# Rescheduling of the late query pieces (normalise, transpose, evacuate, project) at the start of each attention phase, across the Scalar, Vector and Tensor engines

A Trainium2 kernel in raw Bass, reviewed for correctness before it was run.

## The reference

~~~python
import numpy as np
import jax
import jax.numpy as jnp
def _softmax(x, axis=-1):
    return jax.nn.softmax(x, axis=axis)
def _gelu(x):
    return jax.nn.gelu(x, approximate=True)
def _silu(x):
    return jax.nn.silu(x)
def _sigmoid(x):
    return jax.nn.sigmoid(x)
def _layernorm(x, axis=-1, eps=1e-05):
    m = jnp.mean(x, axis=axis, keepdims=True)
    v = jnp.var(x, axis=axis, keepdims=True)
    return (x - m) / jnp.sqrt(v + eps)
def _scatter_add(tgt, idx, src, axis=0):
    return tgt.at[idx].add(src)
def _segment_sum(src, seg, n):
    return jax.ops.segment_sum(src, seg, n)
kernel_name = 'mk_flamingo_gated_d2_seqx_r8_f9cc7d'
def setup_inputs(seed: int=0):
    np.random.seed(seed)
    _w = jnp.asarray
    def _rec_inputs():
        import jax
        import jax.numpy as jnp
        _rk = jax.random.key(seed)
        x = 7.22e-05 + 1 * jax.random.normal(jax.random.fold_in(_rk, 1), (16, 64, 128), jnp.float32)
        _lenS = 64 - jax.random.randint(jax.random.fold_in(_rk, 7), (16,), 0, max(1, 64 // 4) + 1, jnp.int32)
        _lenS2 = 64 - jax.random.randint(jax.random.fold_in(_rk, 8), (16,), 0, max(1, 64 // 4) + 1, jnp.int32)
        _ctx_1024P = jax.random.normal(jax.random.fold_in(_rk, 11), (16, 16, 128), jnp.float32)
        _ctx_1024c = jax.random.dirichlet(jax.random.fold_in(_rk, 511), 0.3 * jnp.ones((16,), jnp.float32), (16, 64))
        _ctx_1024t = jnp.einsum('bsk,bkd->bsd', _ctx_1024c, _ctx_1024P)
        _ctx_1024t = _ctx_1024t * jax.lax.rsqrt(jnp.mean(jnp.square(_ctx_1024t)) + 1e-12) * 0.953939
        ctx_1024 = 4.13588e-05 + 0.999923 * (_ctx_1024t + 0.3 * jax.random.normal(jax.random.fold_in(_rk, 611), (16, 64, 128), jnp.float32))
        fside_1xSxS2_0 = 0.000675642 + 1.00031 * jax.random.normal(jax.random.fold_in(_rk, 12), (1, 64, 64), jnp.float32)
        _validS = jnp.arange(64)[None, :] < _lenS[:, None]
        _validS2 = jnp.arange(64)[None, :] < _lenS2[:, None]
        _causal = jnp.tril(jnp.ones((64, 64), dtype=bool))
        mask_BxS2_bk0 = jnp.logical_not(jnp.broadcast_to(_validS2[:, :], (16, 64)))
        _g = jax.random.normal(jax.random.fold_in(_rk, 9001), (2, 2), jnp.float32)
        _g = jnp.sign(_g) * jnp.maximum(jnp.abs(_g), 1.0) + (_g == 0) * 1.0
        g_xattn = _g[0]
        g_ffn = _g[1]
        return (x, ctx_1024, fside_1xSxS2_0, mask_BxS2_bk0, g_xattn, g_ffn)
    x, ctx_1024, fside_1xSxS2_0, mask_BxS2_bk0, g_xattn, g_ffn = _rec_inputs()
    def _L0_xattn_setup():
        import jax, jax.numpy as jnp
        import numpy as np
        D_MODEL = 128
        NUM_HEADS = 16
        D_K = D_MODEL // NUM_HEADS
        key = jax.random.key(seed)
        ks = jax.random.split(key, 8)
        B, S, D = (4, 256, D_MODEL)
        scale = 1.0 / np.sqrt(D)
        return {'query': jax.random.normal(ks[0], (B, S, D), dtype=jnp.float32), 'key': jax.random.normal(ks[1], (B, S, D), dtype=jnp.float32), 'value': jax.random.normal(ks[2], (B, S, D), dtype=jnp.float32), 'Wq': jax.random.normal(ks[3], (D, D), dtype=jnp.float32) * scale, 'bq': jnp.zeros((D,), dtype=jnp.float32), 'Wk': jax.random.normal(ks[4], (D, D), dtype=jnp.float32) * scale, 'bk': jnp.zeros((D,), dtype=jnp.float32), 'Wv': jax.random.normal(ks[5], (D, D), dtype=jnp.float32) * scale, 'bv': jnp.zeros((D,), dtype=jnp.float32), 'Wo': jax.random.normal(ks[6], (D, D), dtype=jnp.float32) * scale, 'bo': jnp.zeros((D,), dtype=jnp.float32)}
    _L0_xattn_all = _L0_xattn_setup()
    _L0_xattn_in = {k: v for k, v in _L0_xattn_all.items() if k in ('Wq', 'bq', 'Wk', 'bk', 'Wv', 'bv', 'Wo', 'bo')}
    del _L0_xattn_all
    def _L0_ffn_setup():
        import jax, jax.numpy as jnp
        import numpy as np
        B, S, H, F, E = (1, 256, 128, 256, 8)
        def _swiglu(x, wg, wu, wd):
            return jax.nn.silu(x @ wg.T) * (x @ wu.T) @ wd.T
        key = jax.random.key(seed)
        ks = jax.random.split(key, 8)
        sc = 1.0 / np.sqrt(H)
        scf = 1.0 / np.sqrt(F)
        return {'hidden_states': jax.random.normal(ks[0], (B, S, H), jnp.float32), 'gate_w': jax.random.normal(ks[1], (E, H), jnp.float32) * sc, 'shared_gate': jax.random.normal(ks[2], (F, H), jnp.float32) * sc, 'shared_up': jax.random.normal(ks[3], (F, H), jnp.float32) * sc, 'shared_down': jax.random.normal(ks[4], (H, F), jnp.float32) * scf, 'r_gate': jax.random.normal(ks[5], (E, F, H), jnp.float32) * sc, 'r_up': jax.random.normal(ks[6], (E, F, H), jnp.float32) * sc, 'r_down': jax.random.normal(ks[7], (E, H, F), jnp.float32) * scf}
    _L0_ffn_all = _L0_ffn_setup()
    _L0_ffn_in = {k: v for k, v in _L0_ffn_all.items() if k in ('gate_w', 'shared_gate', 'shared_up', 'shared_down', 'r_gate', 'r_up', 'r_down')}
    del _L0_ffn_all
    def _L1_xattn_setup():
        import jax, jax.numpy as jnp
        import numpy as np
        EMBED_DIM = 128
        NUM_HEADS = 16
        HEAD_DIM = EMBED_DIM // NUM_HEADS
        SCALING = float(HEAD_DIM * 1.0) ** (-0.5)
        NEG_INF = float(np.finfo(np.float32).min)
        key = jax.random.key(seed)
        ks = jax.random.split(key, 8)
        B, T, S, E = (2, 256, 256, EMBED_DIM)
        return {'query': jax.random.normal(ks[0], (B, T, E), jnp.float32), 'key': jax.random.normal(ks[1], (B, S, E), jnp.float32), 'value': jax.random.normal(ks[2], (B, S, E), jnp.float32), 'attn_bias': jax.random.normal(ks[3], (1, T, S), jnp.float32), 'key_padding_mask': jax.random.randint(ks[4], (B, S), 0, 2).astype(bool), 'in_proj_w': jax.random.normal(ks[5], (3 * E, E), jnp.float32) * E ** (-0.5), 'in_proj_b': jnp.zeros((3 * E,), jnp.float32), 'out_proj_w': jax.random.normal(ks[6], (E, E), jnp.float32) * E ** (-0.5), 'out_proj_b': jnp.zeros((E,), jnp.float32)}
    _L1_xattn_all = _L1_xattn_setup()
    _L1_xattn_in = {k: v for k, v in _L1_xattn_all.items() if k in ('in_proj_w', 'in_proj_b', 'out_proj_w', 'out_proj_b')}
    del _L1_xattn_all
    def _L1_ffn_setup():
        import jax, jax.numpy as jnp
        import numpy as np
        D_MODEL, D_FF, NUM_EXPERTS, RANK, TOP_K = (128, 512, 8, 16, 2)
        B, S = (8, 256)
        def _expert_ffn(h, wi_w, wo_w, A, Bm):
            inter = jnp.einsum('bsd,fd->bsf', h, wi_w)
            lora = jnp.einsum('bsr,fr->bsf', jnp.einsum('bsd,rd->bsr', h, A), Bm)
            inter = jax.nn.relu(inter + lora)
            return jnp.einsum('bsf,df->bsd', inter, wo_w)
        key = jax.random.key(seed)
        ks = jax.random.split(key, 8)
        hidden_states = jax.random.normal(ks[0], (B, S, D_MODEL), dtype=jnp.float32)
        wi_w = jax.random.normal(ks[1], (D_FF, D_MODEL), dtype=jnp.float32) * (1.0 / np.sqrt(D_MODEL))
        wo_w = jax.random.normal(ks[2], (D_MODEL, D_FF), dtype=jnp.float32) * (1.0 / np.sqrt(D_FF))
        lora_As = jax.random.uniform(ks[3], (NUM_EXPERTS, RANK, D_MODEL), dtype=jnp.float32, minval=-1.0, maxval=1.0) / np.sqrt(D_MODEL)
        lora_Bs = jax.random.normal(ks[4], (NUM_EXPERTS, D_FF, RANK), dtype=jnp.float32) * 0.02
        top_k_indices = jnp.arange(TOP_K, dtype=jnp.int32)
        top_k_values = jax.random.uniform(ks[5], (TOP_K,), dtype=jnp.float32)
        return {'hidden_states': hidden_states, 'wi_w': wi_w, 'wo_w': wo_w, 'lora_As': lora_As, 'lora_Bs': lora_Bs, 'top_k_indices': top_k_indices, 'top_k_values': top_k_values}
    _L1_ffn_all = _L1_ffn_setup()
    _L1_ffn_in = {k: v for k, v in _L1_ffn_all.items() if k in ('wi_w', 'wo_w', 'lora_As', 'lora_Bs', 'top_k_indices', 'top_k_values')}
    del _L1_ffn_all
    return {'x': x, 'ctx_1024': ctx_1024, 'fside_1xSxS2_0': fside_1xSxS2_0, 'mask_BxS2_bk0': mask_BxS2_bk0, 'g_xattn': g_xattn, 'g_ffn': g_ffn, 'L0_xattn_Wq': _L0_xattn_in['Wq'], 'L0_xattn_bq': _L0_xattn_in['bq'], 'L0_xattn_Wk': _L0_xattn_in['Wk'], 'L0_xattn_bk': _L0_xattn_in['bk'], 'L0_xattn_Wv': _L0_xattn_in['Wv'], 'L0_xattn_bv': _L0_xattn_in['bv'], 'L0_xattn_Wo': _L0_xattn_in['Wo'], 'L0_xattn_bo': _L0_xattn_in['bo'], 'L0_ffn_gate_w': _L0_ffn_in['gate_w'], 'L0_ffn_shared_gate': _L0_ffn_in['shared_gate'], 'L0_ffn_shared_up': _L0_ffn_in['shared_up'], 'L0_ffn_shared_down': _L0_ffn_in['shared_down'], 'L0_ffn_r_gate': _L0_ffn_in['r_gate'], 'L0_ffn_r_up': _L0_ffn_in['r_up'], 'L0_ffn_r_down': _L0_ffn_in['r_down'], 'L1_xattn_in_proj_w': _L1_xattn_in['in_proj_w'], 'L1_xattn_in_proj_b': _L1_xattn_in['in_proj_b'], 'L1_xattn_out_proj_w': _L1_xattn_in['out_proj_w'], 'L1_xattn_out_proj_b': _L1_xattn_in['out_proj_b'], 'L1_ffn_wi_w': _L1_ffn_in['wi_w'], 'L1_ffn_wo_w': _L1_ffn_in['wo_w'], 'L1_ffn_lora_As': _L1_ffn_in['lora_As'], 'L1_ffn_lora_Bs': _L1_ffn_in['lora_Bs'], 'L1_ffn_top_k_indices': _L1_ffn_in['top_k_indices'], 'L1_ffn_top_k_values': _L1_ffn_in['top_k_values']}
def reference(x, ctx_1024, fside_1xSxS2_0, mask_BxS2_bk0, g_xattn, g_ffn, L0_xattn_Wq, L0_xattn_bq, L0_xattn_Wk, L0_xattn_bk, L0_xattn_Wv, L0_xattn_bv, L0_xattn_Wo, L0_xattn_bo, L0_ffn_gate_w, L0_ffn_shared_gate, L0_ffn_shared_up, L0_ffn_shared_down, L0_ffn_r_gate, L0_ffn_r_up, L0_ffn_r_down, L1_xattn_in_proj_w, L1_xattn_in_proj_b, L1_xattn_out_proj_w, L1_xattn_out_proj_b, L1_ffn_wi_w, L1_ffn_wo_w, L1_ffn_lora_As, L1_ffn_lora_Bs, L1_ffn_top_k_indices, L1_ffn_top_k_values):
    import jax
    import jax.numpy as jnp
    def _L0_xattn_ref(query, key, value, Wq, bq, Wk, bk, Wv, bv, Wo, bo):
        import jax, jax.numpy as jnp
        import numpy as np
        D_MODEL = 128
        NUM_HEADS = 16
        D_K = D_MODEL // NUM_HEADS
        B, S, D = query.shape
        H, dk = (NUM_HEADS, D_K)
        def proj(x, W, b):
            y = jnp.einsum('bsd,ed->bse', x, W) + b
            return y.reshape(B, -1, H, dk).transpose(0, 2, 1, 3)
        Q = proj(query, Wq, bq)
        K = proj(key, Wk, bk)
        V = proj(value, Wv, bv)
        scores = jnp.einsum('bhqd,bhkd->bhqk', Q, K) / np.sqrt(dk).astype(jnp.float32)
        attn = jax.nn.softmax(scores, axis=-1)
        out = jnp.einsum('bhqk,bhkd->bhqd', attn, V)
        out = out.transpose(0, 2, 1, 3).reshape(B, -1, D)
        return jnp.einsum('bsd,ed->bse', out, Wo) + bo
    def _L0_ffn_ref(hidden_states, gate_w, shared_gate, shared_up, shared_down, r_gate, r_up, r_down):
        import jax, jax.numpy as jnp
        import numpy as np
        B, S, H, F, E = (1, 256, 128, 256, 8)
        def _swiglu(x, wg, wu, wd):
            return jax.nn.silu(x @ wg.T) * (x @ wu.T) @ wd.T
        b, s, h = hidden_states.shape
        x = hidden_states.reshape(-1, h)
        shared_out = _swiglu(x, shared_gate, shared_up, shared_down)
        logits = x @ gate_w.T
        top_id = jnp.argmax(logits, axis=-1)
        score = jax.nn.sigmoid(jnp.max(logits, axis=-1))
        xs = x * score[:, None]
        def body(acc, ws):
            wg, wu, wd, e = ws
            xe = jnp.where((top_id == e)[:, None], xs, 0.0)
            return (acc + _swiglu(xe, wg, wu, wd), None)
        acc0 = jnp.zeros_like(x)
        routed_out, _ = jax.lax.scan(body, acc0, (r_gate, r_up, r_down, jnp.arange(E)))
        return (shared_out + routed_out).reshape(b, s, h)
    def _L1_xattn_ref(query, key, value, attn_bias, key_padding_mask, in_proj_w, in_proj_b, out_proj_w, out_proj_b):
        import jax, jax.numpy as jnp
        import numpy as np
        EMBED_DIM = 128
        NUM_HEADS = 16
        HEAD_DIM = EMBED_DIM // NUM_HEADS
        SCALING = float(HEAD_DIM * 1.0) ** (-0.5)
        NEG_INF = float(np.finfo(np.float32).min)
        B, T, E = query.shape
        S = key.shape[1]
        H, D = (NUM_HEADS, HEAD_DIM)
        w_q, w_k, w_v = (in_proj_w[:E], in_proj_w[E:2 * E], in_proj_w[2 * E:])
        b_q, b_k, b_v = (in_proj_b[:E], in_proj_b[E:2 * E], in_proj_b[2 * E:])
        q = (query @ w_q.T + b_q).reshape(B, T, H, D)
        k = (key @ w_k.T + b_k).reshape(B, S, H, D)
        v = (value @ w_v.T + b_v).reshape(B, S, H, D)
        scores = jnp.einsum('bthd,bshd->bhts', q * SCALING, k)
        scores = scores + attn_bias[None]
        scores = jnp.where(key_padding_mask[:, None, None, :], NEG_INF, scores)
        attn = jax.nn.softmax(scores, axis=-1)
        out = jnp.einsum('bhts,bshd->bthd', attn, v).reshape(B, T, E)
        return out @ out_proj_w.T + out_proj_b
    def _L1_ffn_ref(hidden_states, wi_w, wo_w, lora_As, lora_Bs, top_k_indices, top_k_values):
        import jax, jax.numpy as jnp
        import numpy as np
        D_MODEL, D_FF, NUM_EXPERTS, RANK, TOP_K = (128, 512, 8, 16, 2)
        B, S = (8, 256)
        def _expert_ffn(h, wi_w, wo_w, A, Bm):
            inter = jnp.einsum('bsd,fd->bsf', h, wi_w)
            lora = jnp.einsum('bsr,fr->bsf', jnp.einsum('bsd,rd->bsr', h, A), Bm)
            inter = jax.nn.relu(inter + lora)
            return jnp.einsum('bsf,df->bsd', inter, wo_w)
        out = jnp.zeros_like(hidden_states)
        for k in range(top_k_values.shape[0]):
            A = jnp.take(lora_As, top_k_indices[k], axis=0)
            Bm = jnp.take(lora_Bs, top_k_indices[k], axis=0)
            out = out + top_k_values[k] * _expert_ffn(hidden_states, wi_w, wo_w, A, Bm)
        return out
    x = x + jnp.tanh(g_xattn[0]) * _L0_xattn_ref(_layernorm(x, axis=-1), ctx_1024, ctx_1024, L0_xattn_Wq, L0_xattn_bq, L0_xattn_Wk, L0_xattn_bk, L0_xattn_Wv, L0_xattn_bv, L0_xattn_Wo, L0_xattn_bo)
    x = x + jnp.tanh(g_ffn[0]) * _L0_ffn_ref(_layernorm(x, axis=-1), L0_ffn_gate_w, L0_ffn_shared_gate, L0_ffn_shared_up, L0_ffn_shared_down, L0_ffn_r_gate, L0_ffn_r_up, L0_ffn_r_down)
    x = x + jnp.tanh(g_xattn[1]) * _L1_xattn_ref(_layernorm(x, axis=-1), ctx_1024, ctx_1024, fside_1xSxS2_0, mask_BxS2_bk0, L1_xattn_in_proj_w, L1_xattn_in_proj_b, L1_xattn_out_proj_w, L1_xattn_out_proj_b)
    x = x + jnp.tanh(g_ffn[1]) * _L1_ffn_ref(_layernorm(x, axis=-1), L1_ffn_wi_w, L1_ffn_wo_w, L1_ffn_lora_As, L1_ffn_lora_Bs, L1_ffn_top_k_indices, L1_ffn_top_k_values)
    return x
_drawn_inputs = setup_inputs
def setup_inputs(seed=0):
    import zlib
    import numpy as np
    out = dict(_drawn_inputs(seed))
    spreads = {'g_ffn': (-1.0, 0.2),
     'L0_xattn_bq': (0.0, 0.1),
     'L0_xattn_bk': (0.0, 0.8),
     'L0_xattn_bv': (0.0, 0.1),
     'L0_xattn_bo': (0.0, 0.1),
     'L1_xattn_in_proj_b': (0.0, 0.1),
     'L1_xattn_out_proj_b': (0.0, 0.1)}
    factors = {'L1_ffn_lora_As': 3.47, 'L1_ffn_lora_Bs': 3.47, 'L1_ffn_top_k_values': 8.0}
    for name, (base, spread) in spreads.items():
        noise = np.random.default_rng([zlib.crc32(name.encode()), seed]).standard_normal(out[name].shape)
        drawn = base * np.exp(spread * noise) if base else spread * noise
        out[name] = jnp.asarray(drawn.astype(out[name].dtype))
    for name, factor in factors.items():
        out[name] = (out[name] * factor).astype(out[name].dtype)
    return out
~~~

## The kernel before

This version passed the check below.

Parts that the change does not touch are left out, as marked.

~~~python
from contextlib import ExitStack
import concourse.bass as bass
from concourse import mybir
F32 = mybir.dt.float32
BF16 = mybir.dt.bfloat16
U32 = mybir.dt.uint32
I32 = mybir.dt.int32
ALU = mybir.AluOpType
ACT = mybir.ActivationFunctionType
AX = mybir.AxisListType
B, S, D = 16, 64, 128
H, DK = 16, 8
T = B * S
P = 128
TILES = T // P
CH = 2
TPC = TILES // CH
TC = T // CH
PIECES = 4
TPP = TILES // PIECES
PAIRS = B // 2
UNITS = PAIRS * 2
HH = H // 2
HP = H // 2
E, F = 8, 256
SLOT_TILES = TILES + E - 1
ROW_TILES = E * TILES + SLOT_TILES - TILES
GROUPS = [(0, 4), (4, 8)]
ROW = D + 4
F1 = 512
FB1 = F1 // P
RANK, TOPK = 16, 2
SCALE = DK ** -0.5
EPS = 1e-5
NEG = -3.4028234663852886e38
WK, WV, BK, BV, BQ = 0, D, 2 * D, 2 * D + 1, 2 * D + 2
WQ, WO, WGATE = 2 * D + 3, 3 * D + 3, 4 * D + 3
ATT_COLS = 4 * D + 3 + E
ID, ONESX, W8, THR, TRI8, JT = 0, 128, 192, 200, 208, 272
HM = JT + 16
REG, JP = HM + H // 2, HM + H // 2 + E
CONST_COLS = JP + 16
BO0, BO1, GATES, TOPV = 0, D, 2 * D, 2 * D + 4
ROW_COLS = 2 * D + 4 + TOPK
# ... lines 45 to 49 left out
def build(nc, x_in, ctx_in, att0, att1, consts, constb, rows, shared, rgu, rdn, ffn1, lora, topi,
          bias, mask, tok_ids, empty_in, out):
    with ExitStack() as ctx:
        def sb(name, shape, dt=F32):
            return ctx.enter_context(nc.sbuf_tensor(name, shape, dt))
        def sem(name):
            return ctx.enter_context(nc.semaphore(name))
        bank = [ctx.enter_context(nc.psum_tensor(f"bank{i}", [P, 512], F32)) for i in range(8)]
        xs_dram = nc.dram_tensor("sorted_rows", [ROW_TILES * P, ROW], F32).ap()
        y_dram = nc.dram_tensor("routed_rows", [T, D], F32).ap()
# ... lines 60 to 86 left out
        KT = sb("KT", [P, T])
        QT = sb("QT", [P, 2, T])
# ... lines 89 to 99 left out
        PT = big[:, :].rearrange("p (a t) -> p a t", a=HP)
        hsT = big[:, 0:2 * T].rearrange("p (f t) -> p f t", f=2)
        XS = big[:, 2 * T:2 * T + SLOT_TILES * ROW].rearrange("p (j c) -> p j c", c=ROW)
# ... lines 103 to 140 left out
        tri, ones_bf = cstb[:, 0:P], cstb[:, P:2 * P]
        d_att0, d_att1, d_cst, d_row = map(sem, ("d_att0", "d_att1", "d_cst", "d_row"))
        d_ctx, d_x = [sem(f"d_ctx{c}") for c in range(CH)], [sem(f"d_x{c}") for c in range(CH)]
        d_sh, d_rgu, d_rdn, d_f1, d_bm, d_top, d_lora = map(
# ... lines 145 to 150 left out
        v_chain, a_chain, g_chain = sem("v_chain"), sem("a_chain"), sem("g_chain")
        s_tg, s_bvb, s_ob, s_bo, s_xb = map(sem, ("s_tg", "s_bvb", "s_ob", "s_bo", "s_xb"))
        s_kp, s_kt, s_vp, s_ve, s_qp, s_qt = map(sem, ("s_kp", "s_kt", "s_vp", "s_ve", "s_qp", "s_qt"))
        s_ve_, s_pow, s_nmr, s_xnv, s_xna, s_xT, s_xnT = map(
# ... lines 155 to 165 left out
        XT_BANK = [(2, 3, 4, 5), (7,) * 4, (2, 3, 6, 7), (7,) * 4]
        K_BANK, V_BANK = [(0, 1), (0, 1)], [(6, 7), (0, 1)]
        Q_BANK = XT_BANK[0::2]
        OB_BANK = (7, 2)
        SH_BANKS = [(0, 1), (3, 5), (0, 1), (6, 7)]
        SD_BANK = (3, 5)
        W = (11, 0, 0, 0, 20, 4, 4, 6)
        DN_BANK = (6, 7, 0, 1)
        LG_BANK = (2, 4)
        ACT_HEADS = 3
# ... lines 176 to 188 left out
        def _(sp):
            for c in range(CH):
                sp.dma_start(ctxT[:, cols(c)], ctx_in[:, cols(c)]).then_inc(d_ctx[c], 16)
                sp.dma_start(xr[0][:, tiles(c), :], x_in.rearrange("(i p) d -> p i d", p=P)[:, tiles(c), :])\
                    .then_inc(d_x[c], 16)
            sp.dma_start(row[:, :], bass.AP(rows.tensor, rows.offset, [[0, P], [1, ROW_COLS]])).then_inc(d_row, 16)
            sp.dma_start(tki[:, :], topi).then_inc(d_top, 16)
            sp.dma_start(empty[:, :], empty_in).then_inc(d_empty, 16)
# ... lines 197 to 238 left out
        def _(pool):
# ... lines 240 to 295 left out
            for u in range(UNITS + 5):
                if u < UNITS:
                    U = UNITS + u
                    pool.wait_ge(s_mx, u + 1)
                    pool.wait_ge(s_exp, U - 1)
                    pool.tensor_tensor(Sx[:, u % 2, :].rearrange("p (h k) -> p h k", h=HH),
                                       Sa[:, u % 2, :].rearrange("p (h k) -> p h k", h=HH),
                                       last_bcast(mx[:, u % 4, :], S), ALU.subtract).then_inc(s_sub, 1)
                if u in (0, 2):
                    residual_base(1, u // 2)
                if u in (9, 13, 17, 20):
                    rstd_of(3, (9, 13, 17, 20).index(u))
        @block.scalar
        def _(act):
            act.dma_start(cst[:, :], consts).then_inc(d_cst, 16)
            act.dma_start(wat[0][:, :], att0).then_inc(d_att0, 16)
            act.dma_start(cstb[:, :].bitcast(mybir.dt.uint16), constb).then_inc(d_cst, 16)
            act.wait_ge(s_zb, 1)
            act.activation(tg[:, :], zb[:, 0:4], ACT.Tanh)
            def k_evac(layer, c):
                act.wait_ge(s_kp, CH * layer + c + 1)
                if layer == 1 and c == 0:
                    act.wait_ge(s_kx0, HH - ACT_HEADS)
                    act.wait_ge(s_kx1, 2 * HH)
                act.activation(KT[:, cols(c)], bank[K_BANK[layer][c]][:, :], ACT.Identity,
                               bias=wat[layer][:, BK:BK + 1]).then_inc(s_kt, 1)
            def normalise(q, a):
                act.wait_ge(s_nmr, stat_count(q, a))
                for i in range(a * TPP + (q + 1) % 2, (a + 1) * TPP):
                    ins = act.activation(xn[:, i, :], xres[q][:, i, :], ACT.Identity,
                                         bias=nmr[:, i:i + 1], scale=rstd[:, i:i + 1])
                ins.then_inc(s_xna, 1)
            def xnT_evac(q, a):
                act.wait_ge(s_xT, PIECES * q + a + 1)
                act.activation(xnT[:, cols(a, TPP * P)], bank[XT_BANK[q][a]][:, 0:TPP * P], ACT.Copy).then_inc(s_xnT, 1)
            def shared_tanh(n):
                act.wait_ge(s_shp, n + 1)
                if n >= 2:
                    act.wait_ge(s_shh, n - 1)
                act.activation(tnh[:, n % 2, :], bank[SH_BANKS[n][0]][:, :], ACT.Tanh, scale=0.5).then_inc(s_sht, 1)
            def score_tanh(g):
                w = slice(*GROUPS[g])
                act.wait_ge(s_lmax, g + 1)
                act.activation(th[:, w], lmax[:, w], ACT.Tanh, scale=0.5).then_inc(s_th, 1)
            def relu1(s):
                act.wait_ge(s_z, s + 1)
                if s >= 2:
                    act.wait_ge(s_h1, s - 1)
                act.activation(r1[:, s % 2, :], bank[2 * (s % 3) + 1][:, :], ACT.Relu).then_inc(s_r1, 1)
            def attention(layer):
                for u in range(UNITS + 1):
                    U = UNITS * layer + u
                    if u < UNITS:
                        act.wait_ge(s_sub, U + 1)
                        if U >= 3:
                            act.wait_ge(s_T, U - 2)
                        act.activation(Pe[:, u % 3, :], Sx[:, u % 2, :], ACT.Exp).then_inc(s_exp, 1)
                    if u >= 1:
                        w = u - 1
                        act.wait_ge(s_T, U)
                        act.activation(PT[:, 4 * (w % 2):4 * (w % 2) + 4, cols(w // 2, P)],
                                       bank3(2 + w % 2, 4), ACT.Copy).then_inc(s_pt, 1)
                    q = 2 * layer + 1
                    if u == 0 and layer == 0:
                        normalise(0, 3)
                    if u == 1:
                        for a in (2, 3):
                            xnT_evac(2 * layer, a)
                    if u == 11:
                        normalise(q, 0)
                    if u == 14:
                        xnT_evac(q, 0)
                    if u == 15:
                        normalise(q, 1)
                xnT_evac(q, 1)
                if layer == 0:
                    shared_tanh(0)
                    normalise(q, 2)
                    score_tanh(0)
                    xnT_evac(q, 2)
                    shared_tanh(1)
                    normalise(q, 3)
                    xnT_evac(q, 3)
                    score_tanh(1)
                    shared_tanh(2)
                    shared_tanh(3)
                else:
                    relu1(0)
                    normalise(q, 2)
                    relu1(1)
                    xnT_evac(q, 2)
                    normalise(q, 3)
                    xnT_evac(q, 3)
            act.wait_ge(d_att0, 16)
            k_evac(0, 0)
            for a in (0, 1):
                normalise(0, a)
            xnT_evac(0, 0)
            act.wait_ge(d_cst, 32)
            act.wait_ge(s_kt, 1)
            w = cols(0, TPP * P)
            for h in range(HH - ACT_HEADS, HH):
                act.activation(Kx[:, h, w], KT[:, w], ACT.Copy, scale=cst[:, HM + h:HM + h + 1]).then_inc(s_kxa, 1)
            xnT_evac(0, 1)
            k_evac(0, 1)
            act.wait_ge(d_row, 16)
            act.activation(tg[:, :], row[:, GATES:GATES + 4], ACT.Tanh).then_inc(s_tg, 1)
            normalise(0, 2)
            attention(0)
            for c in range(CH):
                k_evac(1, c)
            for j in range(SLOT_TILES + 2):
                if j < SLOT_TILES:
                    act.wait_ge(s_t1, j + 1)
                    if j >= 2:
                        act.wait_ge(s_gu, j - 1)
                    act.activation(xsT[:, j % 2, :], bank[j % 2][:, 0:P], ACT.Copy).then_inc(s_xsT, 1)
                if 1 <= j <= SLOT_TILES:
                    w = j - 1
                    act.wait_ge(s_gu, w + 1)
                    act.wait_ge(s_shh, 4)
                    if w >= 2:
                        act.wait_ge(s_rh, w - 1)
                    act.activation(tnh[:, w % 2, 0:F], bank[2 + w % 2][:, 0:F], ACT.Tanh, scale=0.5).then_inc(s_rt, 1)
                if j >= 2:
                    w = j - 2
                    act.wait_ge(s_t2, w + 1)
                    if w >= 2:
                        act.wait_ge(s_y, w - 1)
                    act.activation(hrT[:, w % 2, :], bank[4 + w % 2][:, 0:F], ACT.Copy).then_inc(s_hT, 1)
            for a in range(PIECES):
                normalise(2, a)
                if 1 <= a <= 2:
                    xnT_evac(2, a - 1)
            attention(1)
            for s in range(2, CH * FB1):
                relu1(s)
        @block.vector
        def _(dve):
            links = [0]
            def link(ins):
                links[0] += 1
                ins.then_inc(v_chain, 1)
                dve.wait_ge(v_chain, links[0])
            def stats(q, a):
                w = range(a * TPP, (a + 1) * TPP)
                for i in w:
# ... lines 443 to 449 left out
            def mean_rstd(q, a):
                dve.wait_ge(s_pow, stat_count(q, a))
                w = piece(a)
                dve.scalar_tensor_tensor(out=nmr[:, w], in0=mv[:, w, 0], scalar=-1.0,
                                         in1=rstd[:, w], op0=ALU.mult, op1=ALU.mult).then_inc(s_nmr, 1)
            def normalise(q, a):
                mean_rstd(q, a)
                i = a * TPP
                dve.tensor_scalar(xn[:, i, :], xres[q][:, i, :], mv[:, i, 0:1], rstd[:, i:i + 1],
                                  ALU.subtract, ALU.mult).then_inc(s_xnv, 1)
            def bias_cols(layer):
                dve.tensor_scalar(bvb[:, :], ident, 0.0, wat[layer][:, BV:BV + 1], ALU.mult, ALU.add).then_inc(s_bvb, 1)
            def bias_out(layer):
                dve.wait_ge(s_ob, layer + 1)
                link(dve.tensor_tensor(bo[:, :], bank[OB_BANK[layer]][:, 0:D], row[:, (BO0, BO1)[layer]:(BO0, BO1)[layer] + D],
# ... lines 465 to 481 left out
            def unit(layer, u):
                U = UNITS * layer + u
# ... lines 484 to 492 left out
                    sa = Sa[:, u % 2, :].rearrange("p (h k) -> p h k", h=HH)
                    if u >= 2:
                        dve.wait_ge(s_sub, U - 1)
                    dve.tensor_tensor(sa, ps, mid_bcast(bm[:, u // 2, :], HH), ALU.add).then_inc(s_add, 1)
                    dve.wait_ge(s_add, u + 1)
                    dve.tensor_reduce(mx[:, u % 4, :], sa, AX.X, ALU.max).then_inc(s_mx, 1)
            def norm(layer, bp):
                dve.wait_ge(s_av, PAIRS * layer + bp + 1)
                link(dve.reciprocal(oT[:, cols(bp, P)], bank[4 + bp % 2][:, P:2 * P]))
                dve.tensor_tensor(oT[:, cols(bp, P)], bank[4 + bp % 2][:, 0:P], oT[:, cols(bp, P)], ALU.mult)\
                    .then_inc(s_oT, 1)
            def residual(layer, a):
                dve.wait_ge(s_op, PAIRS * layer + TPP * (a + 1))
                dve.wait_ge(s_xb, CH * layer + a // 2 + 1)
                dve.scalar_tensor_tensor(out=xres[2 * layer + 1][:, piece(a), :],
                                         in0=bank[6][:, 0:TPP * D].rearrange("p (i d) -> p i d", i=TPP),
                                         scalar=tg[:, layer:layer + 1], in1=xb[:, piece(a), :],
                                         op0=ALU.mult, op1=ALU.add).then_inc(s_res, 1)
                dve.wait_ge(s_res, (0, RES_L1)[layer] + a + 1)
                stats(2 * layer + 1, a)
            def pick(g):
                t0, t1 = GROUPS[g]
                w, n = slice(t0, t1), t1 - t0
                lg = bank[LG_BANK[g]][:, 0:n * E].rearrange("p (i e) -> p i e", e=E)
                dve.wait_ge(s_lg, g + 1)
                dve.tensor_reduce(lmax[:, w], lg, AX.X, ALU.max).then_inc(s_lmax, 1)
                dve.wait_ge(s_lmax, g + 1)
                link(dve.tensor_tensor(eq[:, w, :], lg, last_bcast(lmax[:, w], E), ALU.is_equal))
                link(dve.tensor_tensor(wv[:, w, :], eq[:, w, :], mid_bcast(cst[:, W8:W8 + E], n), ALU.mult))
                link(dve.tensor_reduce(fmx[:, w], wv[:, w, :], AX.X, ALU.max))
                dve.tensor_tensor(oh[:, w, :], wv[:, w, :], last_bcast(fmx[:, w], E), ALU.is_equal).then_inc(s_oh, 1)
                dve.wait_ge(s_th, g + 1)
                link(dve.tensor_scalar(score[:, w], th[:, w], 0.5, 0.5, ALU.mult, ALU.add))
                dve.tensor_tensor(xs[:, w, 0:D], xn[:, w, :], last_bcast(score[:, w], D), ALU.mult).then_inc(s_xs, 1)
            def place(g):
                t0, t1 = GROUPS[g]
                w, n = slice(t0, t1), t1 - t0
                pre = bank[LG_BANK[g]][:, 64:64 + n * E].rearrange("p (i e) -> p i e", e=E)
                dve.wait_ge(s_pre, g + 1)
                link(dve.tensor_tensor(sl[:, w, :], pre, mid_bcast(cst[:, REG:REG + E], n), ALU.add))
                link(dve.tensor_tensor(slo[:, w, :], sl[:, w, :], oh[:, w, :], ALU.mult))
                link(dve.tensor_reduce(slotf[:, w], slo[:, w, :], AX.X, ALU.add))
                dve.tensor_copy(slot[:, w], slotf[:, w]).then_inc(s_slot, 1)
            def tile_table():
                cnt = bank[LG_BANK[-1]][0:1, 128:128 + E]
                link(dve.tensor_tensor(cmp8[0:1, :, :], last_bcast(cnt, 8), mid_bcast(cst[0:1, THR:THR + 8], E), ALU.is_gt))
                link(dve.tensor_reduce(nt[0:1, :], cmp8[0:1, :, :], AX.X, ALU.add))
                link(dve.tensor_tensor(nt8[0:1, :, :], mid_bcast(nt[0:1, :], E),
                                       cst[0:1, TRI8:TRI8 + 64].rearrange("p (a b) -> p a b", a=E), ALU.mult))
                link(dve.tensor_reduce(endt[0:1, :], nt8[0:1, :, :], AX.X, ALU.add))
                link(dve.tensor_tensor(tej[:, :, :], mid_bcast(endt[0:1, :], SLOT_TILES),
                                       last_bcast(cst[0:1, JT:JT + SLOT_TILES], E), ALU.is_le))
                link(dve.tensor_reduce(tef[:, :], tej[:, :, :], AX.X, ALU.add))
                link(dve.tensor_tensor(tbj[:, :, :], tej[:, :, :], mid_bcast(nt[0:1, :], SLOT_TILES), ALU.mult))
                link(dve.tensor_reduce(tbf[:, :], tbj[:, :, :], AX.X, ALU.add))
                link(dve.tensor_scalar(teo[:, :], tef[:, :], float(E - 1), float(2 * D), ALU.min, ALU.mult))
                link(dve.scalar_tensor_tensor(out=row0f[:, :], in0=tbf[:, :], scalar=-float(P),
                                              in1=cst[0:1, JP:JP + SLOT_TILES], op0=ALU.mult, op1=ALU.add))
                dve.scalar_tensor_tensor(out=row0[:, :], in0=tef[:, :], scalar=float(T),
                                         in1=row0f[:, :], op0=ALU.mult, op1=ALU.add).then_inc(s_te, 1)
            def attention(layer, step):
                q = 2 * layer + 1
                for bp in range(PAIRS):
                    unit(layer, 2 * bp)
                    if bp == 0 and layer == 0:
                        normalise(0, 2)
                        stats(0, 3)
                    if bp in (5, 7):
                        mean_rstd(q, (bp - 5) // 2)
                    unit(layer, 2 * bp + 1)
                    if bp == 0:
                        q_evac(layer, 1)
                        if layer == 0:
                            normalise(0, 3)
                    if bp == 1:
                        if layer == 0:
                            dve.wait_ge(s_zv, 1)
                            v_evac(0, 0)
                        q_evac(layer, 2)
                    if bp == 2:
                        q_evac(layer, 3)
                        if layer == 0:
                            dve.wait_ge(s_tg, 1)
                            dve.wait_ge(d_row, 16)
                            bias_out(0)
                    if bp == 3 and layer == 0:
                        dve.wait_ge(s_zv, CH)
                        v_evac(0, 1)
                    if bp >= 2:
                        norm(layer, bp - 2)
                    if bp in (4, 6):
                        residual(layer, (bp - 4) // 2)
                norm(layer, 6)
                residual(layer, 2)
                step(0)
                norm(layer, 7)
                mean_rstd(q, 2)
                if layer == 0:
                    pick(0)
                residual(layer, 3)
                if layer == 0:
                    place(0)
                else:
                    step(1)
                mean_rstd(q, 3)
                if layer == 0:
                    step(1)
                    pick(1)
                    place(1)
                    tile_table()
                    step(2)
                    step(3)
            def shared_step(n):
                c, f = n // 2, n % 2
                g, up = SH_BANKS[n]
                dve.wait_ge(s_sht, n + 1)
                link(dve.scalar_tensor_tensor(out=gac[:, n % 2, :], in0=tnh[:, n % 2, :], scalar=1.0,
                                              in1=bank[g][:, :], op0=ALU.add, op1=ALU.mult))
                dve.scalar_tensor_tensor(out=hsT[:, f, cols(c)], in0=gac[:, n % 2, :], scalar=0.5,
                                         in1=bank[up][:, :], op0=ALU.mult, op1=ALU.mult).then_inc(s_shh, 1)
            def ffn1_step(s):
                c, f = s // FB1, s % FB1
                dve.wait_ge(s_z, s + 1)
                link(dve.tensor_scalar(r0[:, s % 2, :], bank[2 * (s % 3)][:, :], 0.0, row[:, TOPV:TOPV + 1],
                                       ALU.max, ALU.mult))
                dve.wait_ge(s_r1, s + 1)
                dve.scalar_tensor_tensor(out=h1T[:, f, cols(c)], in0=r1[:, s % 2, :], scalar=row[:, TOPV + 1:TOPV + 2],
                                         in1=r0[:, s % 2, :], op0=ALU.mult, op1=ALU.add).then_inc(s_h1, 1)
            dve.memset(zb[:, :], 0.0).then_inc(s_zb, 1)
            dve.wait_ge(d_x[0], 16)
            for a in (0, 1):
                stats(0, a)
            for a in (0, 1):
                normalise(0, a)
            dve.wait_ge(d_cst, 32)
            dve.wait_ge(s_kt, 1)
            w = cols(0, TPP * P)
            for h in range(HH - ACT_HEADS):
                dve.tensor_scalar(Kx[:, h, w], KT[:, w], cst[:, HM + h:HM + h + 1], None, ALU.mult).then_inc(s_kx0, 1)
            dve.wait_ge(d_x[1], 16)
            stats(0, 2)
            dve.wait_ge(s_zq, 1)
            q_evac(0, 0)
            dve.wait_ge(d_att0, 16)
            bias_cols(0)
            attention(0, shared_step)
            for c in range(CH):
                dve.wait_ge(s_sdn, c + 1)
                dve.scalar_tensor_tensor(out=xb[:, tiles(c), :], in0=bank3(SD_BANK[c], TPC), scalar=tg[:, 2:3],
                                         in1=xres[1][:, tiles(c), :], op0=ALU.mult, op1=ALU.add).then_inc(s_shr, 1)
            dve.wait_ge(d_att1, 16)
            bias_cols(1)
            dve.wait_ge(d_bm, 64)
            link(dve.tensor_scalar(bm[:, :, :], msk[:, :, :], NEG, None, ALU.mult))
            link(dve.tensor_tensor(bm[:, :, :], bm[:, :, :], mid_bcast(bia[:, :], PAIRS), ALU.add))
            for j in range(SLOT_TILES + 2):
                if j < SLOT_TILES:
                    g = bank[2 + j % 2]
                    dve.wait_ge(s_rt, j + 1)
                    link(dve.scalar_tensor_tensor(out=gac[:, j % 2, 0:F], in0=tnh[:, j % 2, 0:F], scalar=1.0,
                                                  in1=g[:, 0:F], op0=ALU.add, op1=ALU.mult))
                    if j >= 2:
                        dve.wait_ge(s_t2, j - 1)
                    dve.scalar_tensor_tensor(out=hr[:, j % 2, :], in0=gac[:, j % 2, 0:F], scalar=0.5,
                                             in1=g[:, F:2 * F], op0=ALU.mult, op1=ALU.mult).then_inc(s_rh, 1)
                if j >= 2:
                    w = j - 2
                    dve.wait_ge(s_y, w + 1)
                    dve.tensor_copy(ys[:, w, :], bank[6 + w % 2][:, 0:D]).then_inc(s_ys, 1)
            for c in range(CH):
                v_evac(1, c)
            bias_out(1)
            for k in range(TOPK):
                dve.wait_ge(s_wl, k + 1)
                if k == 0:
                    dve.wait_ge(d_f1, 16)
                dve.tensor_tensor(weff[:, k, :], bank[4 + k][:, :], wf1[:, 0:F1], ALU.add).then_inc(s_we, 1)
            for a in range(PIECES):
                dve.wait_ge(d_yg[a], 16)
                dve.scalar_tensor_tensor(out=xres[2][:, piece(a), :], in0=yg[:, piece(a), :], scalar=tg[:, 2:3],
                                         in1=xb[:, piece(a), :], op0=ALU.mult, op1=ALU.add).then_inc(s_res, 1)
                dve.wait_ge(s_res, RES_X2 + a + 1)
                if a >= 1:
                    normalise(2, a - 1)
                stats(2, a)
            normalise(2, 3)
            q_evac(1, 0)
            attention(1, ffn1_step)
            for s in range(2, CH * FB1):
                ffn1_step(s)
            for a in range(PIECES):
                dve.wait_ge(s_dn, a + 1)
                dve.scalar_tensor_tensor(out=xres[4][:, piece(a), :],
                                         in0=bank[DN_BANK[a]][:, 0:TPP * D].rearrange("p (i d) -> p i d", i=TPP),
                                         scalar=tg[:, 3:4], in1=xres[3][:, piece(a), :],
                                         op0=ALU.mult, op1=ALU.add).then_inc(s_fin, 1)
        @block.tensor
        def _(pe):
            def mm(o, l, r, first=True, last=True, **k):
                return pe.matmul(o, l, r, start=first, stop=last, **k)
            def keep_warm(b, n):
                for _ in range(n):
                    mm(bank[b][0:32, :].rearrange("p (a c) -> p a c", c=32), zb[:, :], mid_bcast(zb[:, :], TC // 32))
            def k_proj(layer):
                for c in range(CH):
                    pe.wait_ge(d_ctx[c], 16)
                    mm(bank[K_BANK[layer][c]][:, :], wat[layer][:, WK:WK + D], ctxT[:, cols(c)]).then_inc(s_kp, 1)
            def v_proj(layer, c):
                wvt = wat[layer][:, WV:WV + D].rearrange("p (a r d) -> p r a d", r=2, d=DK)
                for n in range(HH):
                    b = c * HH + n
# ... lines 704 to 707 left out
            def out_bias(layer):
                pe.wait_ge(s_bvb, layer + 1)
                mm(bank[OB_BANK[layer]][:, 0:D], bvb[:, :], wat[layer][:, WO:WO + D]).then_inc(s_ob, 1)
            def xn_transpose(q, a):
                n = PIECES * q + a + 1
                if q % 2:
# ... lines 714 to 717 left out
                pe.wait_ge(s_xna, n)
                for k in range(TPP):
                    ins = pe.transpose(bank[XT_BANK[q][a]][:, k * P:(k + 1) * P], xn[:, a * TPP + k, :], ident)
                ins.then_inc(s_xT, 1)
            def q_proj(layer, a):
                pe.wait_ge(s_xnT, PIECES * 2 * layer + a + 1)
                mm(bank[Q_BANK[layer][a]][:, 0:TPP * P], wat[layer][:, WQ:WQ + D], xnT[:, cols(a, TPP * P)])\
                    .then_inc(s_qp, 1)
            def scores(layer, u):
                U = UNITS * layer + u
                bp, hh = u // 2, u % 2
                if u >= 2:
                    if layer == 0:
                        pe.wait_ge(s_sub, U - 1)
                    else:
                        pe.wait_ge(s_add, u - 1)
                for r in range(2):
                    b = 2 * bp + r
                    ins = mm(bank[u % 2][S * r:S * r + S, :].rearrange("p (h k) -> p h k", h=HH),
                             QT[:, hh, b * S:(b + 1) * S], Kx[:, :, b * S:(b + 1) * S])
                ins.then_inc(s_S, 1)
            def transposes(layer, u):
                U = UNITS * layer + u
                if u == 1:
                    pe.wait_ge(s_qt, 2 * (PIECES * layer + 2))
                pe.wait_ge(s_exp, U + 1)
                if U >= 2:
                    pe.wait_ge(s_pt, U - 1)
                for m in range(4):
                    ins = pe.transpose(bank[2 + u % 2][:, m * P:(m + 1) * P], Pe[:, u % 3, m * P:(m + 1) * P], ident)
                ins.then_inc(s_T, 1)
            def values(layer, bp):
                pe.wait_ge(s_pt, UNITS * layer + 2 * bp + 2)
                pe.wait_ge(s_ve, CH * layer + bp // (PAIRS // CH) + 1)
                if bp == 0:
                    pe.wait_ge(s_qt, 2 * PIECES * (layer + 1))
                if bp >= 2:
                    pe.wait_ge(s_oT, PAIRS * layer + bp - 1)
                o = bank[4 + bp % 2]
                for e in range(2):
                    for g in range(4):
                        a = 2 * g + e
                        mm(o[32 * g:32 * g + 32, P:2 * P], onesx[:, e, :],
                           PT[:, a, bp * P:(bp + 1) * P], first=(e == 0), last=(e == 1), tile_position=(0, 32 * g))
                for r in range(2):
                    b = 2 * bp + r
                    for e in range(2):
                        for g in range(4):
                            a = 2 * g + e
                            ins = mm(o[32 * g:32 * g + 32, S * r:S * r + S], Vx[:, b, a, :],
                                     PT[:, a, b * S:(b + 1) * S], first=(e == 0), last=(e == 1), tile_position=(0, 32 * g))
                ins.then_inc(s_av, 1)
            def out_proj(layer, bp):
                pe.wait_ge(s_oT, PAIRS * layer + bp + 1)
                if bp % TPP == 0 and bp:
                    pe.wait_ge(s_res, (0, RES_L1)[layer] + bp // TPP)
                k = bp % TPP
                mm(bank[6][:, k * D:(k + 1) * D], oT[:, bp * P:(bp + 1) * P], wat[layer][:, WO:WO + D]).then_inc(s_op, 1)
            def attention(layer, step):
                q = 2 * layer + 1
                if layer == 1:
                    pe.wait_ge(d_kx, 16 * H)
                    pe.wait_ge(s_ve, 2 * CH)
                for bp in range(PAIRS + 1):
                    if bp == 2:
                        for a in (2, 3):
                            q_proj(layer, a)
                    if bp == 3 and layer == 0:
                        pe.wait_ge(s_bo, 1)
                        v_proj(0, 1)
                    if bp % TPP == 0 and bp < PAIRS:
                        pe.wait_ge(s_qt, 2 * (PIECES * layer + bp // TPP + 1))
                    if layer == 0:
                        if bp == 0:
                            pe.wait_ge(s_kx0, HH - ACT_HEADS)
                            pe.wait_ge(s_kxa, ACT_HEADS)
                            pe.wait_ge(s_kt, CH)
                        if bp == 2:
                            pe.wait_ge(s_kx1, HH)
                        if bp == 4:
                            pe.wait_ge(s_kx1, 2 * HH)
                    for hh in range(2):
                        if bp < PAIRS:
                            scores(layer, 2 * bp + hh)
                        if bp == 0 and hh == 1:
                            if layer == 0:
                                v_proj(0, 0)
                                out_bias(0)
                            keep_warm(XT_BANK[2 * layer][2], (W[3], W[6])[layer])
                            for a in (2, 3):
                                xn_transpose(2 * layer, a)
                        if bp >= 1:
                            transposes(layer, 2 * bp - 2 + hh)
                    if bp >= 2:
                        values(layer, bp - 2)
                    if bp >= 3:
                        out_proj(layer, bp - 3)
                    if bp == 7:
                        xn_transpose(q, 0)
                xn_transpose(q, 1)
                step(0)
                values(layer, 7)
                out_proj(layer, 6)
                if layer == 0:
                    logits(0)
                else:
                    step(1)
                out_proj(layer, 7)
                xn_transpose(q, 2)
            pe.wait_ge(s_zb, 1)
            keep_warm(2, W[0])
            pe.wait_ge(d_att0, 16)
            k_proj(0)
            pe.wait_ge(d_cst, 32)
            keep_warm(2, W[1])
            for a in (0, 1):
                xn_transpose(0, a)
                q_proj(0, a)
            keep_warm(4, W[2])
            def shared_up(n):
                c, f = n // 2, n % 2
                if n == 0:
                    pe.wait_ge(d_sh, 16)
                    pe.wait_ge(s_sub, UNITS)
                if n == 1:
                    pe.wait_ge(s_oT, PAIRS)
                if n == 2:
                    pe.wait_ge(s_shh, 1)
                if n == 3:
                    pe.wait_ge(s_xnT, 2 * PIECES)
                pe.wait_ge(s_xnT, PIECES + 2 * c + 2)
                for k in range(2):
                    ins = mm(bank[SH_BANKS[n][k]][:, :], wsh[:, k * F + f * P:k * F + (f + 1) * P], xnT[:, cols(c)])
                ins.then_inc(s_shp, 1)
            def ffn1_up(s):
                c, f = s // FB1, s % FB1
                pe.wait_ge(s_xnT, PIECES * 3 + 2 * c + 2)
                if s == 0:
                    pe.wait_ge(s_we, TOPK)
                    pe.wait_ge(s_add, UNITS)
                if s == 1:
                    pe.wait_ge(s_pt, 2 * UNITS)
                if s == 2:
                    pe.wait_ge(s_oT, 2 * PAIRS)
                if s >= 3:
                    pe.wait_ge(s_h1, s - 2)
                for k in range(TOPK):
                    ins = mm(bank[2 * (s % 3) + k][:, :], weff[:, k, f * P:(f + 1) * P], xnT[:, cols(c)])
                ins.then_inc(s_z, 1)
            def logits(g):
                t0, t1 = GROUPS[g]
                if g == 0:
                    pe.wait_ge(s_pt, UNITS)
                if g == 1:
                    pe.wait_ge(s_oT, PAIRS - 1)
                pe.wait_ge(s_xnT, PIECES + t1 // TPP)
# ... lines 874 to 897 left out
            keep_warm(7, W[7])
            xn_transpose(1, 3)
            logits(1)
            ranks(1)
# ... lines 902 to 963 left out
            for a in (0, 1):
                xn_transpose(2, a)
                q_proj(1, a)
            keep_warm(6, W[5])
            attention(1, ffn1_up)
            ffn1_up(2)
            xn_transpose(3, 3)
            for s in range(3, CH * FB1):
                ffn1_up(s)
# ... lines 973 to 980 left out
_ORDER = ["x_in", "ctx_in", "att0", "att1", "consts", "constb", "rows", "shared", "rgu", "rdn", "ffn1", "lora",
# ... lines 982 to 1034 left out
def kernel(**inputs):
# ... lines 1036 to 1042 left out
    for name in _ORDER:
        a = _np.ascontiguousarray(packed[name])
        arrays[name] = a
        args.append(nc.dram_tensor(name, a.shape, _mybir.dt.from_np(a.dtype), kind="ExternalInput").ap())
    out = nc.dram_tensor("out", (T, D), F32, kind="ExternalOutput").ap()
# ... lines 1048 to 1051 left out
~~~

## The change

The change spreads the work for query pieces 2 and 3 over the first attention units instead of handling both pieces together. The Vector engine normalises piece 2 and takes the statistics of piece 3 before attention begins. The Tensor engine transposes and projects piece 2 during the first pair and does piece 3 at the start of the third pair, with the Scalar engine's two evacuations split to match. The output-bias combination of layer 0 also moves up to the first pair, where its inputs are already available.

~~~diff
--- before.py
+++ after.py
@@ -357,11 +357,12 @@
                                        bank3(2 + w % 2, 4), ACT.Copy).then_inc(s_pt, 1)
                     q = 2 * layer + 1
                     if u == 0 and layer == 0:
                         normalise(0, 3)
-                    if u == 1:
-                        for a in (2, 3):
-                            xnT_evac(2 * layer, a)
+                    if u == 0:
+                        xnT_evac(2 * layer, 2)
+                    if u == 3:
+                        xnT_evac(2 * layer, 3)
                     if u == 11:
                         normalise(q, 0)
                     if u == 14:
                         xnT_evac(q, 0)
@@ -554,28 +555,25 @@
                 q = 2 * layer + 1
                 for bp in range(PAIRS):
                     unit(layer, 2 * bp)
                     if bp == 0 and layer == 0:
-                        normalise(0, 2)
-                        stats(0, 3)
+                        normalise(0, 3)
                     if bp in (5, 7):
                         mean_rstd(q, (bp - 5) // 2)
                     unit(layer, 2 * bp + 1)
                     if bp == 0:
                         q_evac(layer, 1)
                         if layer == 0:
-                            normalise(0, 3)
+                            dve.wait_ge(s_tg, 1)
+                            dve.wait_ge(d_row, 16)
+                            bias_out(0)
                     if bp == 1:
                         if layer == 0:
                             dve.wait_ge(s_zv, 1)
                             v_evac(0, 0)
                         q_evac(layer, 2)
                     if bp == 2:
                         q_evac(layer, 3)
-                        if layer == 0:
-                            dve.wait_ge(s_tg, 1)
-                            dve.wait_ge(d_row, 16)
-                            bias_out(0)
                     if bp == 3 and layer == 0:
                         dve.wait_ge(s_zv, CH)
                         v_evac(0, 1)
                     if bp >= 2:
@@ -634,8 +632,10 @@
             dve.wait_ge(s_zq, 1)
             q_evac(0, 0)
             dve.wait_ge(d_att0, 16)
             bias_cols(0)
+            normalise(0, 2)
+            stats(0, 3)
             attention(0, shared_step)
             for c in range(CH):
                 dve.wait_ge(s_sdn, c + 1)
                 dve.scalar_tensor_tensor(out=xb[:, tiles(c), :], in0=bank3(SD_BANK[c], TPC), scalar=tg[:, 2:3],
@@ -779,10 +779,10 @@
                     pe.wait_ge(d_kx, 16 * H)
                     pe.wait_ge(s_ve, 2 * CH)
                 for bp in range(PAIRS + 1):
                     if bp == 2:
-                        for a in (2, 3):
-                            q_proj(layer, a)
+                        xn_transpose(2 * layer, 3)
+                        q_proj(layer, 3)
                     if bp == 3 and layer == 0:
                         pe.wait_ge(s_bo, 1)
                         v_proj(0, 1)
                     if bp % TPP == 0 and bp < PAIRS:
@@ -803,10 +803,10 @@
                             if layer == 0:
                                 v_proj(0, 0)
                                 out_bias(0)
                             keep_warm(XT_BANK[2 * layer][2], (W[3], W[6])[layer])
-                            for a in (2, 3):
-                                xn_transpose(2 * layer, a)
+                            xn_transpose(2 * layer, 2)
+                            q_proj(layer, 2)
                         if bp >= 1:
                             transposes(layer, 2 * bp - 2 + hh)
                     if bp >= 2:
                         values(layer, bp - 2)
~~~

## The check

The check is the build for the chip, then a run in the instruction-level simulator with its race detector on. The run must end, and the outputs must be finite and agree with the reference within bounds. The ways it can end:

A. it passes
B. a data race: two accesses to the same memory (SBUF, PSUM or DRAM) that nothing orders, a PSUM bank conflict among them
C. a semaphore race: a wait that different increments can meet, or an increment or clear that is not ordered with a wait and can change what the wait sees
D. deadlock or hang: instructions wait on each other for ever, whether the build finds the cycle, the simulator stops, or the run times out
E. NaN or inf turns up in an output or on the way
F. wrong values: finite, but they differ from the reference by more than the check allows
G. a read of memory that was never written or still holds another tile's data, or an access out of bounds
H. the build refuses the kernel: no space, an operand or instruction that the hardware rules do not allow, or a check of the builder such as low-precision accumulation
I. the chip stops the program with an error

## The review, before the run

The kernel is hand-synchronised. Each engine runs its own stream in order and meets the others only at semaphores, as the Trainium skill's architecture overview states. Moving a wait inside one stream can therefore close a cycle, so that risk comes first.

**Piece 2, layer 0.**
- The Tensor engine at `bp == 0, hh == 1` runs `xn_transpose(0, 2)`, which needs `s_xna >= 3`. The Scalar engine's `normalise(0, 2)` before `attention(0)` supplies it. The Vector half is now issued before `attention(0, shared_step)`.
- `q_proj(0, 2)` then waits for `s_xnT >= 3`, from `xnT_evac(0, 2)` at Scalar `u == 0`.
- That evacuation sits behind `exp(0)` and `normalise(0, 3)`. These need `s_sub >= 1` and the Vector engine's `mean_rstd(0, 3)` after `unit(0, 0)`. `unit(0, 0)` needs `scores(0, 0)`, which is already issued, and `mean_rstd(0, 3)` also waits on `s_pow`, whose statistics, `stats(0, 3)`, are now taken before attention.
- No cycle here.

**Piece 3, layer 0.** This is the place that deserves the least trust.
- Tensor engine: at `bp == 2`, before the `for hh` loop, it runs `xn_transpose(2 * layer, 3)` and `q_proj(layer, 3)`. The latter waits with `pe.wait_ge(s_xnT, PIECES * 2 * layer + a + 1)`, which is `s_xnT >= 4`.
- Transposes issued by then: `transposes(layer, 2 * bp - 2 + hh)` has run at `bp = 1` for units 0 and 1 only, so `s_T = 2`. `transposes(0, 2)` comes in the `hh` loop of `bp = 2`, after `q_proj(0, 3)`.
- Scalar engine: the fourth increment of `s_xnT` is `xnT_evac(0, 3)`, now under `if u == 3`. In that trip the engine first waits for `s_sub >= 4` (met by units 0 to 3), then `s_T >= 1` (met), and runs the exponential.
- It then reaches `act.wait_ge(s_T, U)` with `U = 3`, to evacuate unit 2 into `PT`. This stands before `if u == 3`.
- So `s_T >= 3` needs `transposes(0, 2)`, which is behind `q_proj(0, 3)`. That needs `s_xnT >= 4`, which is behind `s_T >= 3`.
- The Tensor engine stops with `s_xnT = 3` and the Scalar engine with `s_T = 2`. No other shown instruction increments either semaphore.
- The Vector engine then stops in `unit(0, 4)`, because `scores(0, 4)` is never issued.

The old code had both evacuations at `u == 1`, where the wait is only `s_T >= 1`, met by `transposes(0, 0)` at `bp = 1`. At `u == 2` the wait would be `s_T >= 2` and would also be met. Layer 1 repeats the cycle: `s_T >= 19` against `s_xnT >= 12`.

**Checked and found safe.**
- Bank 4: transpose, evacuation, projection and `q_evac(0, 2)` follow `s_xT`, `s_xnT` and `s_qp`. `values(0, 0)` waits for `s_qt >= 8`.
- Bank 5: same chain, and `values` waits for the same count.
- Banks 2 and 3: `transposes(0, 0)` follows `s_qt >= 2`, and `transposes(0, 1)` waits for `s_qt >= 4`. Both are unchanged.
- Bank 7, layer 0: `out_bias(0)` precedes the moved `bias_out(0)` through `s_ob`. `v_proj(0, 1)` still waits for `s_bo`.
- Banks 6 and 7, layer 1: the bank 6 and 7 projections are evacuated before `values(1, 0)` passes `s_qt >= 16`, ahead of `out_proj`.
- `stats(0, 3)` reads tiles covered by the earlier `d_x[1]` wait; `mean_rstd` waits on `s_pow`.
- `s_tg` and `d_row` do not depend on Vector attention work, so the earlier `bias_out(0)` cannot block on itself.
- Increment totals of `s_xnT`, `s_xT`, `s_xnv`, `s_xna`, `s_nmr` and `s_qp` are unchanged. Only their places move.
- No shape, dtype, allocation or arithmetic changes, so a build refusal or wrong numbers have little to come from.

The hidden Pool lines could add a wait, but nothing there can release this two-engine cycle.

Chances: A 2%, B 2%, C 1%, D 93%, E 0.5%, F 0.5%, G 0.5%, H 0.5%, I 0%.

Forecast: D.

## The result

The version deadlocked.

~~~text
DeadlockException: Deadlock detected!
simulate(): machine quiescent with 16 timeline(s) still parked — deadlock:
  core 0 I-1083: parked on SemWait { wait: SyncWait { sync_type: semaphore, id: 168, ant_name: Some("s_S"), wait_mode: sem_ge_imm, wait_value: Some(5), wait_reg: None }, receive_overhead_ns: 7 }
  core 0 I-1085: parked on DeviceAcquire { device: Engine { engine: DVE, component: WAIT_STAGE }, role: OTHER, parts: DeviceParts { mask: 65535, mode: 0 } }
  core 0 I-1809: parked on DeviceAcquire { device: Engine { engine: PE, component: WAIT_STAGE }, role: OTHER, parts: DeviceParts { mask: 65535, mode: 0 } }
  core 0 I-1809: parked on SemWait { wait: SyncWait { sync_type: semaphore, id: 167, ant_name: Some("s_xnT"), wait_mode: sem_ge_imm, wait_value: Some(4), wait_reg: None }, receive_overhead_ns: 29 }
  core 0 I-1812: parked on DeviceAcquire { device: Engine { engine: PE, component: WAIT_STAGE }, role: OTHER, parts: DeviceParts { mask: 65535, mode: 0 } }
  core 0 I-387: parked on SemWait { wait: SyncWait { sync_type: semaphore, id: 161, ant_name: Some("s_var"), wait_mode: sem_ge_imm, wait_value: Some(5), wait_reg: None }, receive_overhead_ns: 35 }
  core 0 I-389: parked on DeviceAcquire { device: Engine { engine: Pool, component: WAIT_STAGE }, role: OTHER, parts: DeviceParts { mask: 65535, mode: 0 } }
  core 0 I-391: parked on DeviceAcquire { device: Engine { engine: Pool, component: WAIT_STAGE }, role: OTHER, parts: DeviceParts { mask: 65535, mode: 0 } }
  core 0 I-393: parked on DeviceAcquire { device: Engine { engine: Pool, component: WAIT_STAGE }, role: OTHER, parts: DeviceParts { mask: 65535, mode: 0 } }
  core 0 I-396: parked on DeviceAcquire { device: Engine { engine: Pool, component: WAIT_STAGE }, role: OTHER, parts: DeviceParts { mask: 65535, mode: 0 } }
  core 0 I-601: parked on SemWait { wait: SyncWait { sync_type: semaphore, id: 173, ant_name: Some("s_T"), wait_mode: sem_ge_imm, wait_value: Some(3), wait_reg: None }, receive_overhead_ns: 8 }
  core 0 I-603: parked on DeviceAcquire { device: Engine { engine: Activation, component: WAIT_STAGE }, role: OTHER, parts: DeviceParts { mask: 65535, mode: 0 } }
  core 0 I-605: parked on DeviceAcquire { device: Engine { engine: Activation, component: WAIT_STAGE }, role: OTHER, parts: DeviceParts { mask: 65535, mode: 0 } }
  core 0 I-71: parked on SemWait { wait: SyncWait { sync_type: semaphore, id: 173, ant_name: Some("s_T"), wait_mode: sem_ge_imm, wait_value: Some(16), wait_reg: None }, receive_overhead_ns: 0 }
  Core 0: PE waits for ACT, ACT waits for PE.
[cut]
~~~

## The repair

A later version passed the same check. Against the failing version:

~~~diff
--- before.py
+++ after.py
@@ -354,19 +354,19 @@
                         w = u - 1
                         act.wait_ge(s_T, U)
                         act.activation(PT[:, 4 * (w % 2):4 * (w % 2) + 4, cols(w // 2, P)],
                                        bank3(2 + w % 2, 4), ACT.Copy).then_inc(s_pt, 1)
                     q = 2 * layer + 1
                     if u == 0 and layer == 0:
                         normalise(0, 3)
                     if u == 0:
                         xnT_evac(2 * layer, 2)
-                    if u == 3:
+                    if u == 2:
                         xnT_evac(2 * layer, 3)
                     if u == 11:
                         normalise(q, 0)
                     if u == 14:
                         xnT_evac(q, 0)
                     if u == 15:
                         normalise(q, 1)
                 xnT_evac(q, 1)
                 if layer == 0:
~~~

## Why

The fault is the distance between a moved line and one that kept its trip. On the Scalar engine, `xnT_evac(2 * layer, 3)` now sits under `if u == 3`. On the Tensor engine, `q_proj(layer, 3)` still sits at the top of trip `bp == 2`, as in the old code, ahead of that trip's `for hh` loop.

**Tensor engine, layer 0, in code order.**
- `bp = 0` issues scores 0 and 1, then transposes and projects piece 2.
- `bp = 1` issues scores 2, transposes 0, scores 3, transposes 1. That makes `s_S` 4 and `s_T` 2.
- `bp = 2` starts with `xn_transpose(0, 3)`, then `q_proj(0, 3)`, whose wait is `PIECES * 2 * layer + a + 1 = 4` on `s_xnT`.
- Scores 4 and transposes 2 come after that wait.

**Scalar engine, layer 0, in code order.**
- `xnT_evac(0, 0)` and `xnT_evac(0, 1)` run before `attention(0)`, and `xnT_evac(0, 2)` runs at `u = 0`, so `s_xnT` is 3.
- At `u = 1` and `u = 2`, `act.wait_ge(s_T, U)` needs 1 and 2, and both are met.
- At `u = 3` the same line needs 3. `xnT_evac(0, 3)`, the fourth increment of `s_xnT`, comes after it in that trip.

So the Tensor engine holds the third `s_T` behind its wait for `s_xnT >= 4`. The Scalar engine holds the fourth `s_xnT` behind its wait for `s_T >= 3`. The tool prints both: `s_xnT` with `wait_value: Some(4)`, `s_T` with `wait_value: Some(3)`, and "PE waits for ACT, ACT waits for PE."

Some of the other parked waits follow from this. `s_S` with `Some(5)` fits the Vector engine at `unit(0, 4)`, since only four scores were issued. The Pool's `s_var >= 5` fits statistics that come later than the Vector engine's stopping point, but the lines that increment `s_var` are left out.

**The repair.** It is one line: `if u == 3:` becomes `if u == 2:`. At `u = 2` the wait is `s_T >= 2`, met by transposes 1 at `bp = 1`, before `q_proj(0, 3)`. The Scalar engine then waits in `xnT_evac(0, 3)` for `s_xT >= 4`. `xn_transpose(0, 3)` supplies that just ahead of the projection's wait. The evacuation raises `s_xnT` to 4 and the Tensor engine goes on.

Layer 1 uses the same code. The failing version would have needed `s_T >= 19` against `s_xnT >= 12`. The repaired one needs `s_T >= 18`, which transposes(1, 1) supplies. The failing run never reached layer 1, so its cycle there is counted, not run.

This is a cure. No wait was removed or lowered; one increment moved ahead of the wait that depended on it. Every other line of the change stayed as it was in the version that passed: the earlier `normalise(0, 2)`, `stats(0, 3)` and `bias_out(0)`, and the split transposes and projections. None of them causes the fault: the old code also had `q_proj(layer, 3)` at the top of `bp == 2`, so the evacuation's move to `u == 3` is enough to close the cycle.

The evidence does not settle which engine issued I-71, parked on `s_T >= 16`. It also does not show whether the repaired schedule is faster.

## On a chip

The same wait cycle would hang a chip, since each engine runs its own instruction stream and meets the others only through semaphores (the Trainium skill, "Trainium Architecture — The Big Picture"). The skill's "Debugging Trainium Hangs" lists unsatisfiable semaphore waits as a cause of kernel hangs. No chip run is shown.

## The review in hindsight

The review was right, and the printed waits match its numbers. The deciding step was placing each increment against the wait ahead of it in its own stream: "It then reaches `act.wait_ge(s_T, U)` with `U = 3`, to evacuate unit 2 into `PT`. This stands before `if u == 3`." Together with the count of transposes issued before `bp == 2`, giving `s_T = 2`, that closed the cycle.

It also predicted the Vector engine's stop in `unit(0, 4)`, which fits the parked `s_S >= 5`. Its remark that at `u == 2` the wait "would also be met" is the repair that later passed. No real flaw shows in the part that decided the result.

## What to carry to other kernels

When a step moves to another trip of a software-pipelined loop, list every wait that now stands ahead of it in its own engine's stream, with its number for that trip. Then count how many of those increments the other engine has issued before it waits for the moved step. Here one trip made the difference: `s_T >= 2` was already issued, while `s_T >= 3` lay behind the waiter. Unchanged increment totals say nothing about this, because only the order changed.
